# A change to a kernel

A Trainium2 kernel in Tile for eight cores. Each change is traced through the code before it is run; then its result is given, and at the end why.

## The inputs

From the reference program:

~~~python
kernel_name = 'mk_conv_seq_d2_conv_nchw512_54bc01'
~~~

The reference program's inputs, by name, type and shape, before any split over the cores:

~~~text
x: bfloat16 [8, 512, 32, 32]
L0_conv_norm_w: bfloat16 [512]
L0_conv_norm_b: bfloat16 [512]
L0_conv_qkv_w: bfloat16 [1536, 512]
L0_conv_qkv_b: bfloat16 [1536]
L0_conv_proj_w: bfloat16 [512, 512]
L0_conv_proj_b: bfloat16 [512]
L1_conv_norm_w: bfloat16 [512]
L1_conv_norm_b: bfloat16 [512]
L1_conv_proj_w: bfloat16 [1536, 512]
L1_conv_proj_b: bfloat16 [1536]
L1_conv_out_w: bfloat16 [512, 512]
L1_conv_out_b: bfloat16 [512]
~~~

## The kernel

This version passes the check below.

~~~python
from contextlib import nullcontext
import concourse.bass as bass
from concourse import mybir
from concourse.libnrt import (
    PhysicalAddress,
    get_dma_mask_from_physical,
    logical_to_physical_core_id,
)
from concourse.kernels import custom_comms
from concourse.masks import make_identity
BF = mybir.dt.bfloat16
F32 = mybir.dt.float32
ALU = mybir.AluOpType
ACTF = mybir.ActivationFunctionType
ET = mybir.EngineType
NK = 4
T = 1024
EPS = 1e-5
RZ_LO, RZ_HI = 1e-30, 1e29
SHIFT = -40.0
CHUNKS = [[(0, 512), (512, 512)], [(0, 512), (512, 256), (768, 256)]]
ORDER = [
    [(0, 0), (1, 0), (0, 1), (1, 1), (0, 2), (0, 3), (1, 2), (1, 3)],
    [(0, 0), (1, 0), (0, 1), (0, 2), (0, 3), (1, 1), (1, 2), (1, 3), (2, 0), (2, 1), (2, 2), (2, 3)],
]
GROUPS = [[(1,), (2, 4), (5, 6), (3, 7)], [(1, 2, 4), (5, 6, 3), (7,)], [(1,), (2, 4), (5, 6), (3,), (7,)]]
NSEM = [0, 4, 7, 12]
NAMES = [
    ("L0_conv_norm_w", "L0_conv_norm_b", "L0_conv_qkv_w", "L0_conv_qkv_b", "L0_conv_proj_w", "L0_conv_proj_b"),
    ("L1_conv_norm_w", "L1_conv_norm_b", "L1_conv_proj_w", "L1_conv_proj_b", "L1_conv_out_w", "L1_conv_out_b"),
]
def input_shard_spec():
    cores = ("core_a", "core_b", "hbm")
    spec = {"x": (cores, None, None, None)}
    for names in NAMES:
        spec[names[2]] = (cores[:2], cores[2])
        spec[names[4]] = (cores[:2], cores[2])
    return spec
OPTIONAL = 1000
class Item:
    def __init__(self, key, fn, cost, ev, earliest, deadline, deps=()):
        self.key, self.fn, self.cost, self.ev = key, fn, cost, ev
        self.earliest, self.deadline, self.deps = earliest, deadline, deps
class Pipe:
    LAT = 0.2
    def __init__(self):
        self.pe = self.dve = self.act = 0.0
        self.bufs = (0.0, 0.0)
        self.s = [0.0] * 3
        self.ready = {}
    def unit(self):
        self.pe = max(self.pe, self.s[0]) + 0.53
        self.act = max(self.act, self.pe + self.LAT) + 0.904
        self.s = self.s[1:] + [self.act + self.LAT]
    def step(self, st, it):
        pe, dve, bufs, ready = st
        start = max([pe, bufs[0]] + [ready.get(d, 0.0) for d in it.deps])
        end = start + it.cost
        dve = max(dve, end + self.LAT) + it.ev
        return end, dve, (bufs[1], dve + 0.1), {**ready, it.key: dve + 0.1}
    def order(self, items):
        keys = {it.key for it in items}
        best = None
        def go(st, left, done):
            nonlocal best
            if best is not None and st[0] >= best[0][0] - 1e-9 and left:
                return
            if not left:
                if best is None or (st[0], st[1]) < (best[0][0], best[0][1]):
                    best = (st, done)
                return
            names = {it.key for it in left}
            cands = [it for it in left if not any(d in names for d in it.deps)]
            cands.sort(key=lambda it: self.step(st, it)[0] - it.cost)
            for it in cands[:4]:
                go(self.step(st, it), [x for x in left if x is not it], done + [it])
        go((self.pe, self.dve, self.bufs, self.ready), list(items), [])
        self.pe, self.dve, self.bufs, self.ready = best[0]
        return best[1]
class LayerWeights:
    pass
def kernel(tc, ins, outs):
    nc = tc.nc
    out = outs[0]
    with (
        tc.sbuf_pool(name="const", bufs=1) as const,
        tc.sbuf_pool(name="work", bufs=1) as work,
        tc.sbuf_pool(name="pp", bufs=20) as pp,
        tc.psum_pool(name="ps_s", bufs=3) as ps_s,
        tc.psum_pool(name="ps_m", bufs=2) as ps_m,
    ):
        ident = const.tile([128, 128], BF, name="ident")
        grp = const.tile([128, 128], F32, name="grp")
        grp2 = const.tile([128, 128], F32, name="grp2")
        recv = [const.tile([128, 7, NK, ln], BF, name=f"recv{c}") for c, (_, ln) in enumerate(CHUNKS[1])]
        xin = const.tile([128, NK, T], BF, name="xin", tag="xy")
        x1 = const.tile([128, NK, T], BF, name="x1")
        rz = const.tile([128, 2, 64], F32, name="rz")
        good = const.tile([128, 16], F32, name="good")
        goods = const.tile([128, 8, 16], F32, name="goods")
        ones = const.tile([128, 1], F32, name="ones")
        junk2 = const.tile([128, 512], BF, name="junk2")
        smraw = const.tile([48, 128], BF, name="smraw")
        smf = const.tile([128, 48], F32, name="smf")
        smb = const.tile([128, 48], BF, name="smb")
        qT = const.tile([128, 4, T], BF, name="qT")
        kT = const.tile([128, 4, T], BF, name="kT")
        vv = const.tile([128, 8, 8, 65], BF, name="v")
        xn = const.tile([128, NK, T], BF, name="xn")
        aT = const.tile([128, 4, T], BF, name="aT")
        xv = ins["x"][0].rearrange("(k p) h w -> p k (h w)", p=128)
        def load_small(L, eng):
            nw, nb, _, qb, _, pb = (ins[n] for n in NAMES[L])
            r = 24 * L
            eng.dma_start(out=smraw[r:r + 4, :], in_=nw.rearrange("(k q) -> k q", q=128))
            eng.dma_start(out=smraw[r + 4:r + 8, :], in_=nb.rearrange("(k q) -> k q", q=128))
            eng.dma_start(out=smraw[r + 8:r + 12, :], in_=pb.rearrange("(k q) -> k q", q=128))
            bv = qb.rearrange("(p h j d) -> j p h d", p=4, h=2, j=3, d=64)
            for j in range(3):
                eng.dma_start(out=smraw[r + 12 + 4 * j:r + 16 + 4 * j, :].rearrange("p (h d) -> p h d", h=2),
                              in_=bv[j])
        def load_weights(L, eng):
            w = LayerWeights()
            qw, pw = ins[NAMES[L][2]], ins[NAMES[L][4]]
            w.raw = const.tile([128, 4, 256], BF, name=f"wraw{L}")
            w.mine = [const.tile([128, 2, 2, 128], BF, name=f"wmine{L}{i}") for i in range(2)]
            w.all = [const.tile([128, 8, 512], BF, name=f"wall{L}{i}") for i in range(2)]
            w.pb = const.tile([128, 4], F32, name=f"pbe{L}")
            w.s0 = 24 * L
            qv = qw.rearrange("(h j d) c -> h d j c", h=2, j=3)
            for h in range(2):
                eng.dma_start(out=w.raw[h * 64:(h + 1) * 64, 0:3, :], in_=qv[h])
            eng.dma_start(out=w.raw[:, 3, :], in_=pw[:, :])
            return w
        def w_ap(L, k, j, p):
            n = (k % 2) * 256 + (j % 2) * 128
            return W[L].all[j // 2][:, 2 * p + k // 2, n:n + 128]
        for k in range(NK):
            nc.sync.dma_start(out=xin[:, k, :], in_=xv[:, k, :])
        W = [load_weights(0, nc.sync), load_weights(1, nc.sync)]
        load_small(1, nc.sync)
        nc.scalar.preload_act_table_set("natural_log_exp_and_others")
        make_identity(nc, ident[:])
        nc.gpsimd.memset(grp[:], 1.0 / 16.0)
        g3 = grp[:].rearrange("p (g e) -> p g e", e=16)
        nc.gpsimd.affine_select(out=g3, in_=g3, compare_op=ALU.is_ge, fill=0.0, base=0,
                                pattern=[[-16, 8], [0, 16]], channel_multiplier=1)
        nc.gpsimd.affine_select(out=g3, in_=g3, compare_op=ALU.is_ge, fill=0.0, base=15,
                                pattern=[[16, 8], [0, 16]], channel_multiplier=-1)
        nc.gpsimd.memset(good[:], 0.0)
        nc.gpsimd.memset(ones[:], 1.0)
        nc.gpsimd.memset(vv[:, :, :, 64:65], 1.0)
        load_small(0, nc.gpsimd)
        nc.gpsimd.tensor_scalar(out=grp2[:], in0=grp[:], scalar1=1.0 / T, scalar2=None, op0=ALU.mult)
        state = {"wide": True, "n": 0}
        def stage(shape, dt):
            if state["wide"] == "m":
                return ps_m.tile(shape, dt, name="stg", tag="m")
            if state["wide"] == "act":
                return ps_s.tile(shape, dt, name="stg", tag="s", padded_shape=None)
            if state["wide"]:
                state["n"] += 1
                if state["n"] % 5 < 3:
                    return ps_s.tile(shape, dt, name="stg", tag="s", padded_shape=None)
            return ps_m.tile(shape, dt, name="stg", tag="m")
        def wt_item(L, i, eng):
            w = W[L]
            pt = stage([128, 2, 2, 128], BF)
            for kk in range(2):
                for j in range(2):
                    nc.tensor.transpose(pt[:, kk, j, :], w.raw[:, 2 * i + j, kk * 128:(kk + 1) * 128], ident[:])
            if eng == "act":
                nc.scalar.copy(w.mine[i][:], pt[:])
            else:
                nc.vector.tensor_copy(w.mine[i][:], pt[:])
            cc = state["cc"]
            sem = cc.sems[15 if L else 13 + i]
            inc = cc.remote_dma_broadcast_einops(w.all[i][:], w.mine[i][:].rearrange("p a b n -> p (a b n)"),
                                                 remote_sem=sem, repeat="R p f -> S p R f")
            if L == 0:
                cc.wait_inc(sem, inc, acquire=[w.all[i][:]])
            elif i == 1:
                cc.wait_inc(sem, 2 * inc, acquire=[t[:] for t in w.all])
        def small_item(L):
            r = 24 * L
            pt = stage([128, 48], BF)
            if L == 0:
                nc.tensor.transpose(pt[:, 0:24], smraw[0:24, :], ident[0:24, 0:24])
            else:
                nc.tensor.transpose(pt[:], smraw[:], ident[0:48, 0:48])
            nc.scalar.copy(smf[:, r:r + 24], pt[:, r:r + 24])
            nc.scalar.copy(smb[:, r:r + 24], pt[:, r:r + 24])
        def pb_item(L):
            w = W[L]
            pt = stage([128, 4], F32)
            for o in range(4):
                for k in range(4):
                    c = w.s0 + 20 + k
                    nc.tensor.matmul(pt[:, o:o + 1], w_ap(L, k, 3, o), smb[:, c:c + 1],
                                     start=(k == 0), stop=(k == 3))
            nc.vector.tensor_add(w.pb[:], pt[:], smf[:, w.s0 + 8:w.s0 + 12])
        scbi = {}
        def gn_coef(L, pt, k0, k1):
            w = W[L]
            if (L, k0) not in scbi:
                if L not in scbi:
                    scbi[L] = (work.tile([128, NK], F32, name=f"sc{L}"), work.tile([128, NK], F32, name=f"bi{L}"))
                scbi[L, k0] = [work.tile([128, k1 - k0], F32, name=f"gn{n}{L}{k0}") for n in ("m", "v", "n", "r")]
            sc, bi = scbi[L]
            msq, var, nm, rstd = scbi[L, k0]
            nc.scalar.activation(out=msq[:], in_=pt[:, 0, :], func=ACTF.Square)
            nc.vector.tensor_scalar(out=nm[:], in0=pt[:, 0, :], scalar1=-1.0, scalar2=None, op0=ALU.mult)
            nc.vector.scalar_tensor_tensor(out=var[:], in0=pt[:, 1, :], scalar=EPS, in1=msq[:], op0=ALU.add,
                                           op1=ALU.subtract)
            nc.vector.tensor_scalar(out=var[:], in0=var[:], scalar1=EPS, scalar2=None, op0=ALU.max)
            nc.scalar.activation(out=rstd[:], in_=var[:], func=ACTF.Ln)
            nc.scalar.activation(out=rstd[:], in_=rstd[:], func=ACTF.Exp, scale=-0.5)
            nc.vector.tensor_mul(sc[:, k0:k1], rstd[:], smf[:, w.s0 + k0:w.s0 + k1])
            for k in range(k0, k1):
                nc.vector.scalar_tensor_tensor(out=bi[:, k:k + 1], in0=sc[:, k:k + 1], scalar=nm[:, k - k0:k - k0 + 1],
                                               in1=smf[:, w.s0 + 4 + k:w.s0 + 5 + k], op0=ALU.mult, op1=ALU.add)
        def gn_write(L, src, c, k, eng):
            sc, bi = scbi[L]
            sl = slice(c * 512, (c + 1) * 512)
            eng.tensor_scalar(out=xn[:, k, sl], in0=src(k, sl), scalar1=sc[:, k:k + 1], scalar2=bi[:, k:k + 1],
                              op0=ALU.mult, op1=ALU.add)
        def gn_write_all(L, src):
            for c in range(2):
                for k in range(NK):
                    gn_write(L, src, c, k, nc.gpsimd if k == 3 else nc.vector)
        def k_mm(L, j, p, t0, ln, pt, ks):
            w = W[L]
            for k in ks:
                nc.tensor.matmul(pt, w_ap(L, k, j, p), xn[:, k, t0:t0 + ln],
                                 start=(k == 0), stop=(k == NK - 1))
        def k_evac(L, j, p, t0, ln, pt, eng):
            dst = (qT if j == 0 else kT)[:, p, t0:t0 + ln]
            col = W[L].s0 + 12 + 4 * j + p
            if eng == "act":
                nc.scalar.activation(out=dst, in_=pt, func=ACTF.Identity, bias=smf[:, col:col + 1])
            else:
                nc.vector.tensor_scalar(out=dst, in0=pt, scalar1=smf[:, col:col + 1], scalar2=None, op0=ALU.add)
        def k_item(L, j, p, t0, ln):
            pt = stage([128, ln], F32)
            k_mm(L, j, p, t0, ln, pt[:], range(NK))
            k_evac(L, j, p, t0, ln, pt[:], "dve")
        def v_mm(L, p, half, pt, ks):
            w = W[L]
            for s in range(4):
                st = half * 4 + s
                for k in ks:
                    nc.tensor.matmul(pt[:, s, :], xn[:, k, st * 128:(st + 1) * 128],
                                     w_ap(L, k, 2, p), start=(k == 0 and s == 0),
                                     stop=(k == NK - 1 and s == 3))
        def v_evac(p, half, pt):
            nc.vector.tensor_copy(
                vv[:, half * 4:(half + 1) * 4, 2 * p:2 * p + 2, 0:64],
                pt.rearrange("q s (h d) -> q s h d", d=64))
        def v_item(L, p, half):
            pt = stage([128, 4, 128], F32)
            v_mm(L, p, half, pt[:], range(NK))
            v_evac(p, half, pt[:])
        def run_layer(L, emit_out, emit_last, extra, head, after_av=None):
            w = W[L]
            chunks = CHUNKS[L]
            ahead = ()
            if head:
                state["wide"] = True
                ahead = head()
            P = {}
            A = {}
            units = []
            for (c, p) in ORDER[L]:
                ni = 512 // chunks[c][1]
                for i0 in range(0, 8, ni):
                    units.append((c, p, i0, ni))
            batches = [units[b:b + 3] for b in range(0, len(units), 3)]
            NB = len(batches)
            first = {}
            mid = {}
            last = {}
            for b, us in enumerate(batches):
                for (c, p, i0, ni) in us:
                    first.setdefault((c, p), b)
                    if i0 + ni > 4:
                        mid.setdefault((c, p), b)
                    last[(c, p)] = b
            def qk_unit(u):
                c, p, i0, ni = u
                t0, ln = chunks[c]
                s = ps_s.tile([128, 2, ni, ln], F32, name="s", tag="s")
                for ii in range(ni):
                    i = i0 + ii
                    for h in range(2):
                        nc.tensor.matmul(s[:, h, ii, :], kT[h * 64:(h + 1) * 64, p, i * 128:(i + 1) * 128],
                                         qT[h * 64:(h + 1) * 64, p, t0:t0 + ln], start=True, stop=True)
                pr = pp.tile([128, 2, ni, ln], BF, name="pr", tag="pr")
                nc.scalar.activation(out=pr[:], in_=s[:], func=ACTF.Exp, scale=0.125, bias=SHIFT)
                for ii in range(ni):
                    P[(c, p, i0 + ii)] = pr[:, :, ii, :]
            def av_finish(c, p, h, pt):
                t0, ln = chunks[c]
                nj = ln // 128
                if (c, p) not in A:
                    A[(c, p)] = pp.tile([128, nj, 128], BF, name="a", tag="a", bufs=3)
                a = A[(c, p)]
                col = (2 * p + h) * 8 + t0 // 128
                r = rz[:, L, col:col + nj]
                nc.vector.reciprocal(r, pt[:, :, 64])
                nc.vector.tensor_tensor(out=a[:, :, h * 64:(h + 1) * 64], in0=pt[:, :, 0:64],
                                        in1=r.unsqueeze(2).broadcast_to([128, nj, 64]), op=ALU.mult)
            def av_item(c, p, h):
                nj = chunks[c][1] // 128
                pt = ps_m.tile([128, nj, 65], F32, name="avp", tag="m")
                for j in range(nj):
                    for i in range(8):
                        nc.tensor.matmul(pt[:, j, :], P[(c, p, i)][:, h, j * 128:(j + 1) * 128],
                                         vv[:, i, 2 * p + h, :], start=(i == 0), stop=(i == 7))
                av_finish(c, p, h, pt)
            def av_part(c, p, pts, part, ends):
                nj = chunks[c][1] // 128
                for h in range(2):
                    for i in part:
                        for j in range(nj):
                            nc.tensor.matmul(pts[h][:, j, :], P[(c, p, i)][:, h, j * 128:(j + 1) * 128],
                                             vv[:, i, 2 * p + h, :], start=(i == 0 and j == 0),
                                             stop=(i == 7 and j == nj - 1))
                for h in range(2 if ends else 0):
                    av_finish(c, p, h, pts[h])
            def t_item(c, p):
                t0, ln = chunks[c]
                nj = ln // 128
                a = A[(c, p)]
                pt = stage([128, nj, 128], BF)
                for j in range(nj):
                    nc.tensor.transpose(pt[:, j, :], a[:, j, :], ident[:])
                nc.vector.tensor_copy(aT[:, p, t0:t0 + ln], pt[:].rearrange("q j t -> q (j t)"))
            def proj_item(c, o):
                t0, ln = chunks[c]
                pt = stage([128, ln], F32)
                for k in range(4):
                    nc.tensor.matmul(pt[:], w_ap(L, k, 3, o), aT[:, k, t0:t0 + ln],
                                     start=(k == 0), stop=(k == 3))
                emit_out(c, o, pt)
            items = []
            add = lambda *a: items.append(Item(*a))
            for p in range(4):
                kw = (("w", (1, p)),)
                add(("k", p, 0), lambda p=p: k_item(L, 1, p, 0, 512), 1.06, 0.66, -1, first[(0, p)] - 1, kw)
                add(("k", p, 1), lambda p=p: k_item(L, 1, p, 512, 512), 1.06, 0.66, -1, mid[(0, p)] - 1, kw)
                for c, (t0, ln) in enumerate(chunks):
                    f = ln / 512
                    add(("q", p, c), lambda p=p, t0=t0, ln=ln: k_item(L, 0, p, t0, ln), 1.06 * f, 0.12 + 0.54 * f, -1,
                        first[(c, p)] - 1, (("w", (0, p)),))
                for hf in range(2):
                    add(("v", p, hf), lambda p=p, hf=hf: v_item(L, p, hf), 1.09, 0.6, -1, last[(0, p)],
                        (("w", (2, p)),))
            done_t = {}
            lastg = ORDER[L][-1]
            for (c, p) in ORDER[L]:
                if (c, p) == lastg:
                    continue
                f = chunks[c][1] / 512
                e = last[(c, p)] + 1
                for h in range(2):
                    add(("av", c, p, h), lambda c=c, p=p, h=h: av_item(c, p, h), 1.15 * f, 0.2 + 0.25 * f, e, e + h,
                        (("v", p, 0), ("v", p, 1)))
                add(("t", c, p), lambda c=c, p=p: t_item(c, p), 0.27 * f, 0.1 + 0.23 * f, e + 1, e + 2,
                    (("av", c, p, 0), ("av", c, p, 1)))
                done_t[c] = max(done_t.get(c, 0), e + 2)
            for c in range(len(chunks) - 1):
                for o in range(4):
                    f = chunks[c][1] / 512
                    add(("o", c, o), lambda c=c, o=o: proj_item(c, o), 1.06 * f, 0.12 + 0.54 * f, done_t[c],
                        done_t[c] + 1, tuple(("t", c, p) for p in range(4)))
            for key, fn, cost, ev, e, d, deps in extra:
                add(key, fn, cost, ev, e, d(first) if callable(d) else d, deps)
            items.sort(key=lambda it: it.deadline)
            state["wide"] = True
            for it in [it for it in items if it.deadline < 0 or it.key in ahead]:
                if it.key not in ahead:
                    it.fn()
                items.remove(it)
            state["wide"] = False
            pipe = Pipe()
            for b, us in enumerate(batches):
                for u in us:
                    qk_unit(u)
                    pipe.unit()
                acc = 0.0
                pace = 0.0
                for it in items:
                    if it.deadline >= NB:
                        break
                    acc += it.cost
                    pace = max(pace, acc / max(1, it.deadline - b + 1))
                floor = 1.1
                pace = max(pace, floor)
                done = 0.0
                sel = []
                for it in list(items):
                    if it.earliest > b:
                        continue
                    if it.deadline > b and done + it.cost * 0.5 > (floor if it.deadline == OPTIONAL else pace):
                        break
                    sel.append(it)
                    items.remove(it)
                    done += it.cost
                order = pipe.order(sel)
                if b == NB - 1:
                    items = order + items
                    break
                for it in order:
                    it.fn()
            c, p = lastg
            t0, ln = chunks[c]
            ni = 512 // ln
            nj = ln // 128
            pa = ps_s.tile([128, 2, 512], F32, name="avl", tag="s")
            pts = [pa[:, h, 0:nj * 65].rearrange("q (j n) -> q j n", n=65) for h in range(2)]
            for it in [it for it in items if it.key[0] == "av"]:
                it.fn()
            av_part(c, p, pts, range(0, 8 - ni), False)
            for it in [it for it in items if it.key[0] != "av"]:
                it.fn()
            fin = []
            def partial(o, ks=range(-1, 3)):
                if -1 in ks:
                    if L == 1 and o == 3:
                        fin.append(ps_m.tile([128, 512], F32, name="fin3", tag="m")[:, 0:ln])
                    else:
                        if o % 2 == 0:
                            both = ps_s.tile([128, 2, 512], F32, name="fin", tag="s")
                            fin.append(both[:, 0, 0:ln])
                            if not (L == 1 and o == 2):
                                fin.append(both[:, 1, 0:ln])
                res = L == 1 and o >= 2
                for k in ks:
                    if k >= 0:
                        nc.tensor.matmul(fin[o], w_ap(L, k, 3, o), aT[:, k, t0:t0 + ln],
                                         start=(k == 0 and not res), stop=False)
                    elif res:
                        nc.tensor.matmul(fin[o], ident[:], x1[:, o, t0:t0 + ln], start=True, stop=False)
            if L == 0:
                partial(0)
            av_part(c, p, pts, range(8 - ni, 8), True)
            if after_av:
                after_av()
            if L == 1:
                partial(0)
            partial(1)
            if L == 1:
                partial(2, (-1,))
            a = A[lastg]
            pt = ps_m.tile([128, nj, 128], BF, name="tl", tag="m")
            for j in range(nj):
                nc.tensor.transpose(pt[:, j, :], a[:, j, :], ident[:])
            nc.vector.tensor_copy(aT[:, p, t0:t0 + ln], pt[:].rearrange("q j t -> q (j t)"))
            def finish(o):
                nc.tensor.matmul(fin[o], w_ap(L, 3, 3, o), aT[:, 3, t0:t0 + ln], start=False, stop=True)
            if L == 0:
                partial(2)
                partial(3)
                for o in range(4):
                    finish(o)
            else:
                partial(2, range(3))
                finish(0)
                finish(1)
                finish(2)
                partial(3)
                finish(3)
            for o in range(4):
                emit_last(c, o, fin[o])
            state["wide"] = True
        def count_good(L):
            t = work.tile([128, 64], F32, name="inwin")
            nc.vector.tensor_scalar(out=t[:], in0=rz[:, L, :], scalar1=RZ_LO, scalar2=None, op0=ALU.is_ge)
            nc.vector.scalar_tensor_tensor(out=t[:], in0=rz[:, L, :], scalar=RZ_HI, in1=t[:], op0=ALU.is_le,
                                           op1=ALU.mult, accum_out=good[:, L:L + 1])
        def slow_path():
            state["wide"] = True
            xr = [pp.tile([128, T], BF, name="pr", tag="pr") for _ in range(NK)]
            for k in range(NK):
                nc.sync.dma_start(out=xr[k][:], in_=xv[:, k, :])
            g2 = [work.tile([128, 2, NK], F32, name=f"g2_{c}") for c in range(2)]
            for L in range(2):
                w = W[L]
                src = (lambda k, sl: xr[k][:, sl]) if L == 0 else (lambda k, sl: x1[:, k, sl])
                if L == 0:
                    gn_write_all(0, src)
                else:
                    for k0 in (0, 2):
                        pt = stage([128, 2, 2], F32)
                        for c in range(2):
                            nc.tensor.matmul(pt[:], grp2[:], g2[c][:, :, k0:k0 + 2], start=(c == 0), stop=(c == 1))
                        gn_coef(1, pt, k0, k0 + 2)
                    gn_write_all(1, src)
                for p in range(4):
                    for c in range(2):
                        k_item(L, 0, p, c * 512, 512)
                        k_item(L, 1, p, c * 512, 512)
                        v_item(L, p, c)
                for p in range(4):
                    with tc.For_i(0, T, 128) as t0:
                        ts = bass.ds(t0, 128)
                        a = pp.tile([128, 1, 128], BF, name="a", tag="a", bufs=3)
                        qs = pp.tile([128, 1, 128], BF, name="a", tag="a", bufs=3)
                        nc.vector.tensor_copy(qs[:, 0, :], qT[:, p, ts])
                        for h in range(2):
                            hs = slice(h * 64, (h + 1) * 64)
                            s = ps_s.tile([128, 1024], F32, name="s", tag="s")
                            for c in range(2):
                                nc.tensor.matmul(s[:, c * 512:(c + 1) * 512], qs[hs, 0, :],
                                                 kT[hs, p, c * 512:(c + 1) * 512], start=True, stop=True)
                            mx = work.tile([128, 1], F32, name="mx", tag="mx", bufs=2)
                            nc.vector.reduce_max(out=mx[:], in_=s[:], axis=mybir.AxisListType.X)
                            nc.vector.tensor_scalar(out=mx[:], in0=mx[:], scalar1=-0.125, scalar2=None, op0=ALU.mult)
                            pr = pp.tile([128, 1024], BF, name="pr", tag="pr")
                            nc.scalar.activation(out=pr[:], in_=s[:], func=ACTF.Exp, scale=0.125, bias=mx[:])
                            tp = ps_m.tile([128, 8, 128], BF, name="stg", tag="m")
                            for j in range(8):
                                nc.tensor.transpose(tp[:, j, :], pr[:, j * 128:(j + 1) * 128], ident[:])
                            prt = pp.tile([128, 8, 128], BF, name="pr", tag="pr")
                            nc.vector.tensor_copy(prt[:], tp[:])
                            av = ps_m.tile([128, 1, 65], F32, name="avp", tag="m")
                            for j in range(8):
                                nc.tensor.matmul(av[:, 0, :], prt[:, j, :], vv[:, j, 2 * p + h, :], start=(j == 0),
                                                 stop=(j == 7))
                            r = work.tile([128, 1], F32, name="rzs", tag="rzs", bufs=2)
                            nc.vector.reciprocal(r[:], av[:, :, 64])
                            nc.vector.tensor_scalar(out=a[:, 0, hs], in0=av[:, 0, 0:64], scalar1=r[:], scalar2=None,
                                                    op0=ALU.mult)
                        tp = ps_m.tile([128, 1, 128], BF, name="stg", tag="m")
                        nc.tensor.transpose(tp[:, 0, :], a[:, 0, :], ident[:])
                        nc.vector.tensor_copy(aT[:, p, ts], tp[:, 0, :])
                for c in range(2):
                    sl = slice(c * 512, (c + 1) * 512)
                    for o in range(4):
                        pt = stage([128, 512], F32)
                        for k in range(4):
                            nc.tensor.matmul(pt[:], w_ap(L, k, 3, o), aT[:, k, sl], start=(k == 0),
                                             stop=(k == 3))
                        if L == 0:
                            nc.vector.scalar_tensor_tensor(out=x1[:, o, sl], in0=pt[:], scalar=w.pb[:, o:o + 1],
                                                           in1=xr[o][:, sl], op0=ALU.add, op1=ALU.add,
                                                           accum_out=g2[c][:, 0, o:o + 1])
                            nc.scalar.activation(out=junk2[:], in_=x1[:, o, sl], func=ACTF.Square,
                                                 accum_out=g2[c][:, 1, o:o + 1])
                        else:
                            nc.vector.scalar_tensor_tensor(out=x1[:, o, sl], in0=pt[:], scalar=w.pb[:, o:o + 1],
                                                           in1=x1[:, o, sl], op0=ALU.add, op1=ALU.add)
            ymine = nc.dram_tensor("slow_mine", [512, T], BF)
            yall = nc.dram_tensor("slow_all", [8 * 512, T], BF)
            nc.sync.dma_start(out=ymine[:, :].rearrange("(o q) t -> q o t", q=128), in_=x1[:])
            custom_comms.collective(tc, "AllGather", ALU.bypass, [list(range(8))], [ymine[:, :]], [yall[:, :]])
            nc.sync.dma_start(out=out[:, :, :, :].rearrange("b c h w -> (b c) (h w)"), in_=yall[:, :])
        with tc.manual_schedule(engines={ET.PE}):
            with tc.collective(replica_groups=[list(range(8))], sems=16,
                               shared_outs=[t[:] for t in recv + [goods] + W[0].all + W[1].all]) as cc:
                state["cc"] = cc
                def warm(n):
                    pt = ps_m.tile([128, 512], F32, name="warm", tag="m")
                    for _ in range(n):
                        nc.tensor.matmul(pt[:], ident[:], xin[:, 0, 0:512], start=True, stop=True)
                idle = xn[:, 3, 512:1024]
                nc.vector.memset(idle, 0.0)
                pt = ps_m.tile([128, 512], F32, name="warm", tag="m")
                for _ in range(13):
                    nc.tensor.matmul(pt[:], xn[:, 3, 512:640], idle, start=True, stop=True)
                wt_item(0, 0, "act")
                wt_item(0, 1, "dve")
                small_item(0)
                warm(1)
                s0 = work.tile([128, 2, NK], F32, name="s0")
                st = work.tile([128, NK, 2, 6], F32, name="st")
                sa = work.tile([128, NK, 2], F32, name="sa")
                mv = work.tile([128, NK, 2], F32, name="mv")
                half = {(1, 1), (2, 1)}
                for k in range(NK):
                    for c in range(2):
                        xs = xin[:, k, c * 512:(c + 1) * 512]
                        if (k, c) in half:
                            nc.scalar.activation(out=junk2[:], in_=xs, func=ACTF.Identity, scale=1.0 / T,
                                                 accum_out=sa[:, k, 0:1])
                            nc.scalar.activation(out=junk2[:], in_=xs, func=ACTF.Square, scale=1.0 / 32.0,
                                                 accum_out=sa[:, k, 1:2])
                        else:
                            nc.vector.bn_stats(out=st[:, k, c, :], in_=xs)
                    if (k, 1) in half:
                        nc.vector.bn_aggr(out=mv[:, k, :], in_=st[:, k, 0:1, :])
                    else:
                        nc.vector.bn_aggr(out=mv[:, k, :], in_=st[:, k, :, :])
                nc.vector.tensor_mul(s0[:, 1, :], mv[:, :, 0], mv[:, :, 0])
                nc.vector.tensor_add(s0[:, 1, :], s0[:, 1, :], mv[:, :, 1])
                nc.vector.tensor_copy(s0[:, 0, :], mv[:, :, 0])
                for k, _ in sorted(half):
                    nc.vector.scalar_tensor_tensor(out=s0[:, :, k], in0=s0[:, :, k], scalar=0.5, in1=sa[:, k, :],
                                                   op0=ALU.mult, op1=ALU.add)
                pt = stage([128, 2, NK], F32)
                nc.tensor.matmul(pt[:], grp[:], s0[:], start=True, stop=True)
                gn_coef(0, pt, 0, NK)
                warm(7)
                gn_write_all(0, lambda k, sl: xin[:, k, sl])
                def head0():
                    m = [ps_m.tile([128, 512], F32, name="hd", tag="m") for _ in range(2)]
                    k_mm(0, 0, 0, 0, 512, m[0][:], range(NK))
                    k_evac(0, 0, 0, 0, 512, m[0][:], "act")
                    k_mm(0, 1, 0, 0, 512, m[1][:], range(NK))
                    for t0 in (0, 256):
                        k_evac(0, 1, 0, t0, 256, m[1][:, t0:t0 + 256], "dve")
                    return [("k", 0, 0), ("q", 0, 0)]
                x1s = lambda k, sl: x1[:, k, sl]
                g1 = [work.tile([128, 2, NK], F32, name=f"g1_{c}") for c in range(2)]
                def out0(c, o, pt, ap=False):
                    t0, ln = CHUNKS[0][c]
                    nc.vector.scalar_tensor_tensor(out=x1[:, o, t0:t0 + ln], in0=pt if ap else pt[:], scalar=W[0].pb[:, o:o + 1],
                                                   in1=xin[:, o, t0:t0 + ln], op0=ALU.add, op1=ALU.add,
                                                   accum_out=g1[c][:, 0, o:o + 1])
                    nc.scalar.activation(out=junk2[:, 0:ln], in_=x1[:, o, t0:t0 + ln], func=ACTF.Square,
                                         accum_out=g1[c][:, 1, o:o + 1])
                extra0 = [(("pb", 0), lambda: pb_item(0), 0.4, 0.1, 9, 10, ())]
                extra0 += [(("sm", 1), lambda: small_item(1), 0.1, 0.1, 4, 6, ())]
                extra0 += [(("w1", i), lambda i=i: wt_item(1, i, "dve"), 0.27, 0.33, 6, 8 + i, ()) for i in range(2)]
                NC0 = len(CHUNKS[0])
                run_layer(0, out0, lambda c, o, pt: out0(c, o, pt, True), extra0, head0)
                heads = [("k", 0, 0), ("q", 0, 0), ("v", 0, 0)]
                def head1():
                    warm(6)
                    for g in range(2):
                        pt = ps_m.tile([128, 2, 2], F32, name="gst", tag="m")
                        for c in range(NC0):
                            nc.tensor.matmul(pt[:], grp2[:], g1[c][:, :, 2 * g:2 * g + 2], start=(c == 0),
                                             stop=(c == NC0 - 1))
                        gn_coef(1, pt, 2 * g, 2 * g + 2)
                        gn_write(1, x1s, 0, 2 * g, nc.vector if g else nc.gpsimd)
                        gn_write(1, x1s, 0, 2 * g + 1, nc.vector)
                        warm((4, 6)[g])
                    for k, eng in enumerate((nc.gpsimd, nc.gpsimd, nc.vector, nc.gpsimd)):
                        gn_write(1, x1s, 1, k, eng)
                    m = [ps_m.tile([128, 512], F32, name="hd", tag="m") for _ in range(2)]
                    sa = ps_s.tile([128, 2, 512], F32, name="hs", tag="s")
                    vview = sa[:, 0, :].rearrange("q (s n) -> q s n", s=4)
                    for ks in ((0, 1), (2, 3)):
                        k_mm(1, 0, 0, 0, 512, m[0][:], ks)
                        if ks[0]:
                            k_evac(1, 0, 0, 0, 512, m[0][:], "act")
                        k_mm(1, 1, 0, 0, 512, m[1][:], ks)
                        if ks[0]:
                            for t0 in (0, 256):
                                k_evac(1, 1, 0, t0, 256, m[1][:, t0:t0 + 256], "dve")
                        v_mm(1, 0, 0, vview, ks)
                    v_evac(0, 0, vview)
                    count_good(0)
                    return heads
                extra1 = [(("pb", 1), lambda: pb_item(1), 0.4, 0.1, 8, 10, ())]
                y = const.tile([128, NK * T], BF, name="y", tag="xy")
                ych = [y[:, NK * t0:NK * (t0 + ln)].rearrange("q (o t) -> q o t", o=NK) for t0, ln in CHUNKS[1]]
                def send(cc, c, sems):
                    t0, ln = CHUNKS[1][c]
                    for arm in tc.SwitchCoreId([ET.Pool, ET.SP], n=128):
                        rank = arm.logical % 8
                        base = arm.logical - rank
                        phys = [logical_to_physical_core_id(base + r, arm.node_id_4, trn_type="TRN2")
                                for r in range(8)]
                        if rank == 0:
                            if c == 0:
                                cc.wait_entry_barrier(synchronizes=[r[:] for r in recv])
                            ov = [out[r].rearrange("(o q) h w -> q o (h w)", q=128)[:, :, t0:t0 + ln] for r in range(8)]
                            nc.sync.dma_start(out=ov[0], in_=ych[c])
                            for g, ranks in enumerate(GROUPS[c]):
                                n = sum(bin(get_dma_mask_from_physical(phys[r], phys[0])).count("1") for r in ranks)
                                cc.wait_inc(sems[g], n, acquire=[recv[c][:, r - 1] for r in ranks])
                                for r in ranks:
                                    nc.sync.dma_start(out=ov[r], in_=recv[c][:, r - 1])
                        else:
                            pa = PhysicalAddress.from_phys(phys[0], node_id=arm.node_id_4)
                            cc.remote_dma(recv[c][:, rank - 1], ych[c], remote_sem=sems[[rank in g for g in GROUPS[c]].index(True)], pid=pa.pnc,
                                          routing_id=pa.rid,
                                          dma_engine_mask=get_dma_mask_from_physical(phys[rank], phys[0]))
                cnt = [0, 0, 0]
                with nullcontext():
                    def out1(c, o, pt):
                        t0, ln = CHUNKS[1][c]
                        nc.vector.scalar_tensor_tensor(out=ych[c][:, o, :], in0=pt[:], scalar=W[1].pb[:, o:o + 1],
                                                       in1=x1[:, o, t0:t0 + ln], op0=ALU.add, op1=ALU.add)
                        cnt[c] += 1
                        if cnt[c] == 4:
                            send(cc, c, cc.sems[NSEM[c]:NSEM[c + 1]])
                    def last1(c, o, pt):
                        col = W[1].pb[:, o:o + 1]
                        t0, ln = CHUNKS[1][c]
                        if o >= 2:
                            nc.scalar.activation(out=ych[c][:, o, :], in_=pt, func=ACTF.Identity, bias=col)
                        else:
                            nc.vector.scalar_tensor_tensor(out=ych[c][:, o, :], in0=pt, scalar=col,
                                                           in1=x1[:, o, t0:t0 + ln], op0=ALU.add, op1=ALU.add)
                        if o == 3:
                            send(cc, c, cc.sems[NSEM[c]:NSEM[c + 1]])
                    def flag_out():
                        count_good(1)
                        inc = cc.remote_dma_broadcast_einops(goods[:], good[:], remote_sem=cc.sems[12],
                                                             repeat="R p f -> S p R f")
                        cc.wait_inc(cc.sems[12], inc, acquire=[goods[:]])
                    run_layer(1, out1, last1, extra1, head1, flag_out)
            total = work.tile([128, 1], F32, name="total")
            nc.vector.reduce_sum(out=total[:], in_=goods[:, :, 0:2], axis=mybir.AxisListType.XY)
            pt = stage([128, 1], F32)
            nc.tensor.matmul(pt[0:1, :], total[:], ones[:], start=True, stop=True)
            bad = work.tile([1, 1], mybir.dt.int32, name="bad")
            nc.vector.tensor_scalar(out=bad[:], in0=pt[0:1, :], scalar1=float(8 * 128 * 128), scalar2=None,
                                    op0=ALU.not_equal)
        flag = nc.values_load(bad[0:1, 0:1], min_val=0, max_val=1)
        with tc.If(flag != 0, preferred_fallthrough_block=False):
            slow_path()
~~~

## The check

Each version is built for the chip and then run in the instruction-level simulator with its race detector on. The run must end, and the outputs must be finite and agree with the reference within bounds. A version can fail by a data race, a semaphore race, a deadlock, NaN or inf, wrong values, a read of memory that it has not written, or a refusal by the build. The simulator fills memory that was never written with NaN and refuses most reads of bytes that still belong to an earlier tile. Tile gives a tile its slot at its first write; tiles of one tag take their slots in the order in which the code first writes them, while other ready work may be reordered; a deadlock over slots is found when the kernel is built. The race detector takes semaphore waits and drains, with what follows from them, as order. Queue order serves between TensorE's matmuls and transposes, except in the row-tile case below; on another engine it does not order a compute instruction's write after an earlier compute instruction's read, whatever the distance. It also counts as data races, when nothing orders them, two engines on one PSUM bank and 32-partition quadrant, reads included; two matmuls from different row tiles of one tiling mode into one bank and quadrant; and two Pool instructions in which different Q7 cores both read or both write the same 16 partitions, the cores being counted from each operand's start partition. A wait on an engine's compute instruction covers its earlier compute instructions. Most reads of SBUF or PSUM bytes last written under another tensor's name are refused, padding included.

## Change 1, to the kernel above

~~~diff
--- before.py
+++ after.py
@@ -18,7 +18,7 @@
 EPS = 1e-5
 RZ_LO, RZ_HI = 1e-30, 1e29
 SHIFT = -40.0
-CHUNKS = [[(0, 512), (512, 512)], [(0, 512), (512, 256), (768, 256)]]
+CHUNKS = [[(0, 512), (512, 512)], [(0, 512), (512, 384), (896, 128)]]
 ORDER = [
     [(0, 0), (1, 0), (0, 1), (1, 1), (0, 2), (0, 3), (1, 2), (1, 3)],
     [(0, 0), (1, 0), (0, 1), (0, 2), (0, 3), (1, 1), (1, 2), (1, 3), (2, 0), (2, 1), (2, 2), (2, 3)],
@@ -288,21 +288,22 @@
             def qk_unit(u):
                 c, p, i0, ni = u
                 t0, ln = chunks[c]
-                s = ps_s.tile([128, 2, ni, ln], F32, name="s", tag="s")
+                n = ni * ln
+                s = ps_s.tile([128, 2, 512], F32, name="s", tag="s")
                 for ii in range(ni):
                     i = i0 + ii
                     for h in range(2):
-                        nc.tensor.matmul(s[:, h, ii, :], kT[h * 64:(h + 1) * 64, p, i * 128:(i + 1) * 128],
+                        nc.tensor.matmul(s[:, h, ii * ln:(ii + 1) * ln], kT[h * 64:(h + 1) * 64, p, i * 128:(i + 1) * 128],
                                          qT[h * 64:(h + 1) * 64, p, t0:t0 + ln], start=True, stop=True)
-                pr = pp.tile([128, 2, ni, ln], BF, name="pr", tag="pr")
-                nc.scalar.activation(out=pr[:], in_=s[:], func=ACTF.Exp, scale=0.125, bias=SHIFT)
+                pr = pp.tile([128, 2, 512], BF, name="pr", tag="pr")
+                nc.scalar.activation(out=pr[:, :, 0:n], in_=s[:, :, 0:n], func=ACTF.Exp, scale=0.125, bias=SHIFT)
                 for ii in range(ni):
-                    P[(c, p, i0 + ii)] = pr[:, :, ii, :]
+                    P[(c, p, i0 + ii)] = pr[:, :, ii * ln:(ii + 1) * ln]
             def av_finish(c, p, h, pt):
                 t0, ln = chunks[c]
                 nj = ln // 128
                 if (c, p) not in A:
-                    A[(c, p)] = pp.tile([128, nj, 128], BF, name="a", tag="a", bufs=3)
+                    A[(c, p)] = pp.tile([128, nj, 128], BF, name="a", tag="a", bufs=5)
                 a = A[(c, p)]
                 col = (2 * p + h) * 8 + t0 // 128
                 r = rz[:, L, col:col + nj]
@@ -504,8 +505,8 @@
                 for p in range(4):
                     with tc.For_i(0, T, 128) as t0:
                         ts = bass.ds(t0, 128)
-                        a = pp.tile([128, 1, 128], BF, name="a", tag="a", bufs=3)
-                        qs = pp.tile([128, 1, 128], BF, name="a", tag="a", bufs=3)
+                        a = pp.tile([128, 1, 128], BF, name="a", tag="a", bufs=5)
+                        qs = pp.tile([128, 1, 128], BF, name="a", tag="a", bufs=5)
                         nc.vector.tensor_copy(qs[:, 0, :], qT[:, p, ts])
                         for h in range(2):
                             hs = slice(h * 64, (h + 1) * 64)
~~~

### Trace

1. The hunks, in the diff's order.
- `CHUNKS[1]` becomes (0,512), (512,384), (896,128). This reaches `recv`, `ych`, `send`, `rz` columns, `units`, `q`/`av`/`t`/`o` items and the layer 1 tail.
- `qk_unit`: `s` and `pr` become `[128, 2, 512]`, indexed `ii * ln:(ii + 1) * ln`. The exp covers `0:n` and `P` takes flat slices.
- `av_finish`: tag `a` goes from `bufs=3` to 5.
- `slow_path`: both `a`-tag tiles go to `bufs=5`.

2. Units of layer 1. `ni = 512 // ln` gives 1, 1, 4 for the three chunks. Chunk 0 has 4×8 units, chunk 1 has 4×8 and chunk 2 has 4×2, so 72 units and NB = 24. In `ORDER[1]`, (0,0) is 0–7, (1,0) 8–15, (0,1) 16–23, (0,2) 24–31, (0,3) 32–39, (1,1) 40–47, (1,2) 48–55, (1,3) 56–63, (2,0) 64–65, (2,1) 66–67, (2,2) 68–69, (2,3) 70–71. Every key 0 to 7 enters `P` for each group: `i0 = 0, 4` with `ii` 0..3 in chunk 2.

3. Does a score matmul cross a bank, or do two row tiles share one? `kT[h * 64:...]` puts h=0 and h=1 on different row tiles. `s[:, h, ...]` spans 512 fp32, 2048 bytes, so h selects a bank. With ln=384 the columns are 0:384; with ln=128 they are 0, 128, 256 and 384 onward. The Trainium skill's PSUM page requires a matmul output to stay in one 2 KiB bank, and it does. Repeated `start=True` in one bank clears bits, not data, and none of these pieces accumulates. Both concerns end at the fixed 512 stride.

4. Is anything unwritten read? For ln=384, n=384: exp reads `s[:, :, 0:384]`, all of it written, and writes the same span of `pr`. `P[(1, p, i)]` is `pr[:, :, 0:384]`, and AV reads `j*128` for j 0..2, up to 384. Columns 384:512 are never read. For ln=128, n=512 and all columns are written. Layer 0 has n=512 throughout.

5. Can the 20 `pr` slots lock up, now that chunk 1 holds 8 tiles per group? `av` has earliest `last+1` and deadlines e and e+1. Items with `deadline <= b` come first in the sorted list and cannot hit the `break`. For a group starting at unit 8g, the last batch is floor((8g+7)/3), and its second AV follows batch last+2, by which at most unit 8g+15 is issued. That is 16 live tiles. Middle case (1,1): units 40–47, last 15, AV by batch 17, units to 53. Exp 71 needs the slot of unit 51 in (1,2), whose AV is done by batch 20. No cycle.

6. Do items precede their uses? `k(0,1)`: `mid[(0,0)]` is unit 4, batch 1, deadline 0. `q(1,0)`: first unit 8, batch 2, deadline 1. `q(1,1)`: unit 40, batch 13, deadline 12. `q(2,0)`: unit 64, batch 21, deadline 20; `q(2,3)`: unit 70, batch 23, deadline 22. `v(1)` has deadline 7 and `av(0,1)` earliest 8. `pb` is done by batch 10; the first `o` is at `done_t[0]` = 13+3 = 16. All writes come earlier in code than the reads.

7. The tail. `last` for (1,3) and (2,0) is 21, (2,1) 22, (2,2) 23. So `t(1,3)` and `t(2,0)` have earliest 23 and deadline 24, `o(1,*)` earliest 24, `t(2,1)` earliest 24 and `t(2,2)` 25. Batch 23 breaks with `items = order + items`. The tail then runs all `av`, then the first half of `av_part`, then the rest. In the rest, `t(1,3)` precedes `o(1,*)` with deadline 25, and `t(2,0..2)` all run before `partial`.

8. Would the `a` tag block there? All AVs precede the remaining transposes, so `a` of (1,3), (2,0), (2,1) and (2,2) can be live together: four. With three slots the fourth would wait for a transpose behind it on PE. There are now five, and (2,3) is written only in `av_part(..., True)`, after the transposes. `t(1,2)` has deadline 20, so nothing older remains. This closes on `bufs=5`.

9. Other tail slots. `pa` takes a `ps_s` slot after an early exp. Its views are `pa[:, h, 0:65]`, one bank per h. `range(0, 4)` needs unit 70 and `range(4, 8)` unit 71; `start` holds once per h, at i=0, j=0. The `fin` pair then waits on exps of units already issued, whose `pr` slots are free by step 5. In `ps_m`, `av`, `stg`, `tl` and `fin3` are each evacuated by DVE without needing later PE work. `proj_item(1, o)` is 384 fp32, 1536 bytes; AV with nj=3 is 780 bytes. One bank each.

10. `rz` columns: t0=512 gives 4, 5, 6; t0=896 gives 7. Together with 0–3, all 64 are written before `count_good(1)` in `after_av`, so the constant `8 * 128 * 128` still matches. For nj=1 the operands are `[128, 1]` and `[128, 1, 64]`, legal.

11. Space in bytes per partition. `recv` 57344 (ln sum still 1024); xy, x1, qT, kT, xn, aT 49152; vv 8320; weights 40960; pr 40960; a 5120; small const with 32-byte padding about 4032; work about 1376. The sum is about 207264 against about 208 KiB. That leaves about 5.6 KB, after growth of 2048.

12. Sends. `ych[1]` is `y[:, 2048:3584]` and `ych[2]` `y[:, 3584:4096]`: disjoint. `recv[c][:, rank - 1]` is `[128, 4, ln]`, matching. The expected count n comes from engine masks alone, so the size does not enter. `NSEM` slices and `GROUPS` are untouched. Code order remains send 0, send 1, flag, send 2: send 1 fires at `cnt[1] == 4` in the tail, before `flag_out`. Other ranks never wait for rank 0's receives, so the later send adds no cycle.

13. `slow_path`: the `a` tag has `bufs=5` at all three sites; its `pr` tiles keep 2048 bytes. Consistent.

14. Weighing. No step found a failure. The riskiest new access is `av_finish` for (2,2) writing a fourth live `a` tile before the tail transposes; `bufs=5` closes it. SBUF space and the builder's treatment of the new shapes leave a small doubt. The forecast is a pass.

Verdict before the run: it passes the check (chance of passing: 88 in 100).

### Result

The version passed the check.

## Why change 1 passed

A near version deadlocked:

~~~text
concourse.bass_interp.DeadlockException: Deadlock detected!
Tile a_3245 (needed by I-3247, InstTensorTensor from kernel.py::311) is waiting for a slot of tag 'a' (without tag= or offset=, a tile's tag is its name) of pool 'pp' (bufs=3); all of that tag's slots are held by a_3126, a_3138, a_3222.
Tile stg_3267 (needed by I-3268, InstMatmult from kernel.py::337) is waiting for a slot of tag 'm' of pool 'ps_m' (bufs=2); all of that tag's slots are held by avp_3236, avp_3248.
If the tiles on a line above must be live at the same time, raise bufs= for their tag or give some of them another tag.
[cut]
~~~

From that version to this one:

~~~diff
--- before.py
+++ after.py
@@ -304,5 +304,5 @@
                 nj = ln // 128
                 if (c, p) not in A:
-                    A[(c, p)] = pp.tile([128, nj, 128], BF, name="a", tag="a", bufs=3)
+                    A[(c, p)] = pp.tile([128, nj, 128], BF, name="a", tag="a", bufs=5)
                 a = A[(c, p)]
                 col = (2 * p + h) * 8 + t0 // 128
@@ -506,6 +506,6 @@
                     with tc.For_i(0, T, 128) as t0:
                         ts = bass.ds(t0, 128)
-                        a = pp.tile([128, 1, 128], BF, name="a", tag="a", bufs=3)
-                        qs = pp.tile([128, 1, 128], BF, name="a", tag="a", bufs=3)
+                        a = pp.tile([128, 1, 128], BF, name="a", tag="a", bufs=5)
+                        qs = pp.tile([128, 1, 128], BF, name="a", tag="a", bufs=5)
                         nc.vector.tensor_copy(qs[:, 0, :], qT[:, p, ts])
                         for h in range(2):
~~~

The riskiest place is the end of layer 1. `(512, 384), (896, 128)` makes `ni` 1 for chunk 1 and 4 for chunk 2, so each chunk 2 group has only two units. The last batch is 21 for (1,3) and (2,0), 22 for (2,1) and 23 for (2,2). Their `t` items have `earliest` 23, 23, 24 and 25, while batch 23 breaks off. The tail then runs every item with `it.key[0] == "av"` before any transpose, so four `a` tiles are live together.

With `bufs=3`, the near version's message shows the cycle. `a_3126, a_3138, a_3222` are likely (1,3), (2,0), (2,1), and `a_3245` is likely (2,2). I-3247, the multiply in `av_finish`, lacks its slot, so `avp_3236` is not released. `stg_3267`, the first output of a transpose that would free an `a`, needs an `m` slot, and `avp_3236, avp_3248` hold both.

`bufs=5` in `av_finish` breaks this: the fourth tile has a slot, both `avp` tiles drain and the transposes proceed. The rule comes from the code's tail order and the message's slot accounting. In the old split, the units gave NB = 22 and (2,0) was transposed by batch 20, so three slots were enough.

On a chip. No chip run of this version is shown, and a pass in the simulator leaves that open.

The trace in hindsight. Step 8 decided it: four live `a` tiles against five slots, matching the near version's message with three. It has one false number: "`t(1,2)` has deadline 20". (1,2) has units 48–55, last batch 18, `e` = 19, so the transpose deadline `e + 2` is 21. That is still before the break at batch 23, so the count of four stands. Step 9 also names the wrong engine for `fin3`: in `last1`, outputs with `o >= 2` are evacuated by `nc.scalar.activation`, so ScalarE, not DVE, reads it; that read needs no later PE work either, so the step's conclusion holds. The counts in steps 5, 6, 9 and 10 recompute correctly, and the bytes of step 11 sum to 207264. The pass settles the doubts left in step 14: the space fits and the builder accepts the new shapes. `slow_path` taken at run time is not shown by this result.

To carry over. When chunk sizes change in a kernel whose tail runs deferred producers before the transposes that free their tiles, recompute each group's last batch and count the tiles live in the tail against `bufs`.
